# Pool set-up ordering, semaphore lifetime between phases, and step counting in the two layer norms

A Trainium2 kernel in raw Bass, reviewed for correctness before it was run.

## The reference

~~~python
import numpy as np
import jax
import jax.numpy as jnp
def _softmax(x, axis=-1):
    return jax.nn.softmax(x, axis=axis)
def _gelu(x):
    return jax.nn.gelu(x, approximate=True)
def _silu(x):
    return jax.nn.silu(x)
def _sigmoid(x):
    return jax.nn.sigmoid(x)
def _layernorm(x, axis=-1, eps=1e-05):
    m = jnp.mean(x, axis=axis, keepdims=True)
    v = jnp.var(x, axis=axis, keepdims=True)
    return (x - m) / jnp.sqrt(v + eps)
def _scatter_add(tgt, idx, src, axis=0):
    return tgt.at[idx].add(src)
def _segment_sum(src, seg, n):
    return jax.ops.segment_sum(src, seg, n)
kernel_name = 'mk_flamingo_gated_d2_seqx_r2_f53e9f'
def setup_inputs(seed: int=0):
    np.random.seed(seed)
    _w = jnp.asarray
    def _rec_inputs():
        import jax
        import jax.numpy as jnp
        _rk = jax.random.key(seed)
        x = 7.22e-05 + 1 * jax.random.normal(jax.random.fold_in(_rk, 1), (8, 512, 512), jnp.float32)
        _lenS = 512 - jax.random.randint(jax.random.fold_in(_rk, 7), (8,), 0, max(1, 512 // 4) + 1, jnp.int32)
        _lenS2 = 120 - jax.random.randint(jax.random.fold_in(_rk, 8), (8,), 0, max(1, 120 // 4) + 1, jnp.int32)
        _ctx_1024P = jax.random.normal(jax.random.fold_in(_rk, 11), (8, 16, 512), jnp.float32)
        _ctx_1024c = jax.random.dirichlet(jax.random.fold_in(_rk, 511), 0.3 * jnp.ones((16,), jnp.float32), (8, 120))
        _ctx_1024t = jnp.einsum('bsk,bkd->bsd', _ctx_1024c, _ctx_1024P)
        _ctx_1024t = _ctx_1024t * jax.lax.rsqrt(jnp.mean(jnp.square(_ctx_1024t)) + 1e-12) * 0.953939
        ctx_1024 = 4.13588e-05 + 0.999923 * (_ctx_1024t + 0.3 * jax.random.normal(jax.random.fold_in(_rk, 611), (8, 120, 512), jnp.float32))
        _validS = jnp.arange(512)[None, :] < _lenS[:, None]
        _validS2 = jnp.arange(120)[None, :] < _lenS2[:, None]
        _causal = jnp.tril(jnp.ones((512, 512), dtype=bool))
        mask_BxS2_ik0 = jnp.where(jnp.broadcast_to(_validS2[:, :], (8, 120)), 0, 1).astype(jnp.int32)
        _g = jax.random.normal(jax.random.fold_in(_rk, 9001), (2, 2), jnp.float32)
        _g = jnp.sign(_g) * jnp.maximum(jnp.abs(_g), 1.0) + (_g == 0) * 1.0
        g_xattn = _g[0]
        g_ffn = _g[1]
        return (x, ctx_1024, mask_BxS2_ik0, g_xattn, g_ffn)
    x, ctx_1024, mask_BxS2_ik0, g_xattn, g_ffn = _rec_inputs()
    def _L0_xattn_setup():
        import jax, jax.numpy as jnp
        import numpy as np
        D_MODEL = 512
        NUM_HEADS = 16
        D_K = D_MODEL // NUM_HEADS
        def _split_heads(x):
            B, S, _ = x.shape
            return x.reshape(B, S, NUM_HEADS, D_K).transpose(0, 2, 1, 3)
        key = jax.random.key(seed)
        ks = jax.random.split(key, 7)
        B, S = (4, 1024)
        scale = 1.0 / np.sqrt(D_MODEL)
        return {'Q': jax.random.normal(ks[0], (B, S, D_MODEL), dtype=jnp.float32), 'K': jax.random.normal(ks[1], (B, S, D_MODEL), dtype=jnp.float32), 'V': jax.random.normal(ks[2], (B, S, D_MODEL), dtype=jnp.float32), 'W_q': jax.random.normal(ks[3], (D_MODEL, D_MODEL), dtype=jnp.float32) * scale, 'W_k': jax.random.normal(ks[4], (D_MODEL, D_MODEL), dtype=jnp.float32) * scale, 'W_v': jax.random.normal(ks[5], (D_MODEL, D_MODEL), dtype=jnp.float32) * scale, 'W_o': jax.random.normal(ks[6], (D_MODEL, D_MODEL), dtype=jnp.float32) * scale}
    _L0_xattn_all = _L0_xattn_setup()
    _L0_xattn_in = {k: v for k, v in _L0_xattn_all.items() if k in ('W_q', 'W_k', 'W_v', 'W_o')}
    del _L0_xattn_all
    def _L0_ffn_setup():
        import jax, jax.numpy as jnp
        import numpy as np
        DM, NEXPERTS, SETS, ESIZE = (512, 32, 4, 32)
        B, S = (2, 4096)
        key = jax.random.key(seed)
        ks = jax.random.split(key, 7)
        sc = 0.02
        return {'x': jax.random.normal(ks[0], (B, S, DM), jnp.float32), 'Wc': jax.random.normal(ks[1], (DM, NEXPERTS, SETS), jnp.float32) * sc, 'bc': jax.random.normal(ks[2], (NEXPERTS, SETS), jnp.float32) * sc, 'W1': jax.random.normal(ks[3], (NEXPERTS, SETS, DM, ESIZE), jnp.float32) * sc, 'b1': jax.random.normal(ks[4], (NEXPERTS, SETS, ESIZE), jnp.float32) * sc, 'W2': jax.random.normal(ks[5], (NEXPERTS, SETS, DM, ESIZE), jnp.float32) * sc, 'b2': jax.random.normal(ks[6], (NEXPERTS, SETS, DM), jnp.float32) * sc}
    _L0_ffn_all = _L0_ffn_setup()
    _L0_ffn_in = {k: v for k, v in _L0_ffn_all.items() if k in ('Wc', 'bc', 'W1', 'b1', 'W2', 'b2')}
    del _L0_ffn_all
    def _L1_xattn_setup():
        import jax, jax.numpy as jnp
        import numpy as np
        D = 512
        H = 16
        HD = D // H
        def _split_heads(x):
            B, L, _ = x.shape
            return x.reshape(B, L, H, HD).transpose(0, 2, 1, 3)
        key = jax.random.key(seed)
        ks = jax.random.split(key, 12)
        B, Lq, Lk = (2, 1024, 1024)
        scale = 1.0 / np.sqrt(D)
        inp = {'query_input': jax.random.normal(ks[0], (B, Lq, D), jnp.float32), 'key_input': jax.random.normal(ks[1], (B, Lk, D), jnp.float32), 'value_input': jax.random.normal(ks[2], (B, Lk, D), jnp.float32), 'key_mask': jax.random.randint(ks[3], (B, Lk), 0, 2, jnp.int32), 'Wq': jax.random.normal(ks[4], (D, D), jnp.float32) * scale, 'bq': jnp.zeros((D,), jnp.float32), 'Wk': jax.random.normal(ks[5], (D, D), jnp.float32) * scale, 'bk': jnp.zeros((D,), jnp.float32), 'Wv': jax.random.normal(ks[6], (D, D), jnp.float32) * scale, 'bv': jnp.zeros((D,), jnp.float32), 'Wo': jax.random.normal(ks[7], (D, D), jnp.float32) * scale, 'bo': jnp.zeros((D,), jnp.float32)}
        return inp
    _L1_xattn_all = _L1_xattn_setup()
    _L1_xattn_in = {k: v for k, v in _L1_xattn_all.items() if k in ('Wq', 'bq', 'Wk', 'bk', 'Wv', 'bv', 'Wo', 'bo')}
    del _L1_xattn_all
    def _L1_ffn_setup():
        import jax, jax.numpy as jnp
        import numpy as np
        DIM = 512
        def _reference_tuple_inner(x, W_r, W_k, W_v, mu_r, mu_k):
            B, T, C = x.shape
            x_prev = jnp.concatenate([jnp.zeros((B, 1, C), x.dtype), x[:, :-1, :]], axis=1)
            xr = mu_r * x + (1.0 - mu_r) * x_prev
            xk = mu_k * x + (1.0 - mu_k) * x_prev
            r = jax.nn.sigmoid(jnp.einsum('btc,dc->btd', xr, W_r))
            k = jnp.einsum('btc,dc->btd', xk, W_k)
            k_act = jnp.square(jax.nn.relu(k))
            out = r * jnp.einsum('btc,dc->btd', k_act, W_v)
            new_state = x[:, -1, :]
            return (out, new_state)
        key = jax.random.key(seed)
        ks = jax.random.split(key, 6)
        B, T, C = (8, 1024, DIM)
        x = jax.random.normal(ks[0], (B, T, C), dtype=jnp.float32)
        s = 1.0 / np.sqrt(C)
        W_r = jax.random.uniform(ks[1], (C, C), jnp.float32, -s, s)
        W_k = jax.random.uniform(ks[2], (C, C), jnp.float32, -s, s)
        W_v = jax.random.uniform(ks[3], (C, C), jnp.float32, -s, s)
        mu_r = jax.random.uniform(ks[4], (C,), jnp.float32)
        mu_k = jax.random.uniform(ks[5], (C,), jnp.float32)
        return {'x': x, 'W_r': W_r, 'W_k': W_k, 'W_v': W_v, 'mu_r': mu_r, 'mu_k': mu_k}
    _L1_ffn_all = _L1_ffn_setup()
    _L1_ffn_in = {k: v for k, v in _L1_ffn_all.items() if k in ('W_r', 'W_k', 'W_v', 'mu_r', 'mu_k')}
    del _L1_ffn_all
    return {'x': x, 'ctx_1024': ctx_1024, 'mask_BxS2_ik0': mask_BxS2_ik0, 'g_xattn': g_xattn, 'g_ffn': g_ffn, 'L0_xattn_W_q': _L0_xattn_in['W_q'], 'L0_xattn_W_k': _L0_xattn_in['W_k'], 'L0_xattn_W_v': _L0_xattn_in['W_v'], 'L0_xattn_W_o': _L0_xattn_in['W_o'], 'L0_ffn_Wc': _L0_ffn_in['Wc'], 'L0_ffn_bc': _L0_ffn_in['bc'], 'L0_ffn_W1': _L0_ffn_in['W1'], 'L0_ffn_b1': _L0_ffn_in['b1'], 'L0_ffn_W2': _L0_ffn_in['W2'], 'L0_ffn_b2': _L0_ffn_in['b2'], 'L1_xattn_Wq': _L1_xattn_in['Wq'], 'L1_xattn_bq': _L1_xattn_in['bq'], 'L1_xattn_Wk': _L1_xattn_in['Wk'], 'L1_xattn_bk': _L1_xattn_in['bk'], 'L1_xattn_Wv': _L1_xattn_in['Wv'], 'L1_xattn_bv': _L1_xattn_in['bv'], 'L1_xattn_Wo': _L1_xattn_in['Wo'], 'L1_xattn_bo': _L1_xattn_in['bo'], 'L1_ffn_W_r': _L1_ffn_in['W_r'], 'L1_ffn_W_k': _L1_ffn_in['W_k'], 'L1_ffn_W_v': _L1_ffn_in['W_v'], 'L1_ffn_mu_r': _L1_ffn_in['mu_r'], 'L1_ffn_mu_k': _L1_ffn_in['mu_k']}
def reference(x, ctx_1024, mask_BxS2_ik0, g_xattn, g_ffn, L0_xattn_W_q, L0_xattn_W_k, L0_xattn_W_v, L0_xattn_W_o, L0_ffn_Wc, L0_ffn_bc, L0_ffn_W1, L0_ffn_b1, L0_ffn_W2, L0_ffn_b2, L1_xattn_Wq, L1_xattn_bq, L1_xattn_Wk, L1_xattn_bk, L1_xattn_Wv, L1_xattn_bv, L1_xattn_Wo, L1_xattn_bo, L1_ffn_W_r, L1_ffn_W_k, L1_ffn_W_v, L1_ffn_mu_r, L1_ffn_mu_k):
    import jax
    import jax.numpy as jnp
    def _L0_xattn_ref(Q, K, V, W_q, W_k, W_v, W_o):
        import jax, jax.numpy as jnp
        import numpy as np
        D_MODEL = 512
        NUM_HEADS = 16
        D_K = D_MODEL // NUM_HEADS
        def _split_heads(x):
            B, S, _ = x.shape
            return x.reshape(B, S, NUM_HEADS, D_K).transpose(0, 2, 1, 3)
        q = _split_heads(Q @ W_q.T)
        k = _split_heads(K @ W_k.T)
        v = _split_heads(V @ W_v.T)
        scores = jnp.einsum('bhqd,bhkd->bhqk', q, k) / jnp.sqrt(jnp.float32(D_K))
        probs = jax.nn.softmax(scores, axis=-1)
        out = jnp.einsum('bhqk,bhkd->bhqd', probs, v)
        B, H, S, dk = out.shape
        out = out.transpose(0, 2, 1, 3).reshape(B, S, H * dk)
        return out @ W_o.T
    def _L0_ffn_ref(x, Wc, bc, W1, b1, W2, b2):
        import jax, jax.numpy as jnp
        import numpy as np
        DM, NEXPERTS, SETS, ESIZE = (512, 32, 4, 32)
        B, S = (2, 4096)
        b, s, d = x.shape
        g = Wc.shape[1]
        grouped = x.reshape(b, s // g, g, d)
        logits = jnp.einsum('bntd,des->bntes', grouped, Wc) + bc
        tie = jnp.linspace(0.0, 1e-06, g, dtype=x.dtype).reshape(-1, 1, 1)
        logits = logits + tie
        perm = (logits == jnp.max(logits, axis=-3, keepdims=True)).astype(x.dtype)
        permuted = jnp.einsum('bntd,bntes->bnesd', grouped, perm)
        inner = jax.nn.relu(jnp.einsum('bnesd,esdf->bnesf', permuted, W1) + b1)
        result_permuted = jnp.einsum('bnesf,esdf->bnesd', inner, W2) + b2
        result = jnp.einsum('bnesd,bntes->bntd', result_permuted, perm)
        return result.reshape(b, s, d)
    def _L1_xattn_ref(query_input, key_input, value_input, key_mask, Wq, bq, Wk, bk, Wv, bv, Wo, bo):
        import jax, jax.numpy as jnp
        import numpy as np
        D = 512
        H = 16
        HD = D // H
        def _split_heads(x):
            B, L, _ = x.shape
            return x.reshape(B, L, H, HD).transpose(0, 2, 1, 3)
        B = query_input.shape[0]
        q = _split_heads(query_input @ Wq.T + bq)
        k = _split_heads(key_input @ Wk.T + bk)
        v = _split_heads(value_input @ Wv.T + bv)
        scores = jnp.einsum('bhqd,bhkd->bhqk', q, k) / jnp.sqrt(jnp.float32(HD))
        mask = key_mask[:, None, None, :]
        scores = jnp.where(mask == 0, jnp.float32(-1e+30), scores)
        attn = jax.nn.softmax(scores, axis=-1)
        ctx = jnp.einsum('bhqk,bhkd->bhqd', attn, v)
        ctx = ctx.transpose(0, 2, 1, 3).reshape(B, -1, D)
        return ctx @ Wo.T + bo
    def _L1_ffn_ref(x, W_r, W_k, W_v, mu_r, mu_k):
        import jax, jax.numpy as jnp
        import numpy as np
        DIM = 512
        def _reference_tuple_inner(x, W_r, W_k, W_v, mu_r, mu_k):
            B, T, C = x.shape
            x_prev = jnp.concatenate([jnp.zeros((B, 1, C), x.dtype), x[:, :-1, :]], axis=1)
            xr = mu_r * x + (1.0 - mu_r) * x_prev
            xk = mu_k * x + (1.0 - mu_k) * x_prev
            r = jax.nn.sigmoid(jnp.einsum('btc,dc->btd', xr, W_r))
            k = jnp.einsum('btc,dc->btd', xk, W_k)
            k_act = jnp.square(jax.nn.relu(k))
            out = r * jnp.einsum('btc,dc->btd', k_act, W_v)
            new_state = x[:, -1, :]
            return (out, new_state)
        return _reference_tuple_inner(x, W_r, W_k, W_v, mu_r, mu_k)[0]
    x = x + jnp.tanh(g_xattn[0]) * _L0_xattn_ref(_layernorm(x, axis=-1), ctx_1024, ctx_1024, L0_xattn_W_q, L0_xattn_W_k, L0_xattn_W_v, L0_xattn_W_o)
    x = x + jnp.tanh(g_ffn[0]) * _L0_ffn_ref(_layernorm(x, axis=-1), L0_ffn_Wc, L0_ffn_bc, L0_ffn_W1, L0_ffn_b1, L0_ffn_W2, L0_ffn_b2)
    x = x + jnp.tanh(g_xattn[1]) * _L1_xattn_ref(_layernorm(x, axis=-1), ctx_1024, ctx_1024, mask_BxS2_ik0, L1_xattn_Wq, L1_xattn_bq, L1_xattn_Wk, L1_xattn_bk, L1_xattn_Wv, L1_xattn_bv, L1_xattn_Wo, L1_xattn_bo)
    x = x + jnp.tanh(g_ffn[1]) * _L1_ffn_ref(_layernorm(x, axis=-1), L1_ffn_W_r, L1_ffn_W_k, L1_ffn_W_v, L1_ffn_mu_r, L1_ffn_mu_k)
    return x
_drawn_inputs = setup_inputs
def setup_inputs(seed=0):
    import zlib
    import numpy as np
    out = dict(_drawn_inputs(seed))
    spreads = {'g_ffn': (-1.0, 0.6),
     'L1_xattn_bq': (0.0, 0.355),
     'L1_xattn_bk': (0.0, 2.0),
     'L1_xattn_bv': (0.0, 0.1),
     'L1_xattn_bo': (0.0, 0.1)}
    factors = {'L0_ffn_b1': 30.245, 'L1_ffn_W_r': 3.919, 'L1_ffn_mu_r': 8.0}
    for name, (base, spread) in spreads.items():
        noise = np.random.default_rng([zlib.crc32(name.encode()), seed]).standard_normal(out[name].shape)
        drawn = base * np.exp(spread * noise) if base else spread * noise
        out[name] = jnp.asarray(drawn.astype(out[name].dtype))
    for name, factor in factors.items():
        out[name] = (out[name] * factor).astype(out[name].dtype)
    return out
~~~

## The kernel before

This version failed with a data race:

~~~text
RaceCondition: Serialization hazard (Pool instruction with Q7 core 0 writing SBUF partitions 96-111 then Pool instruction with Q7 core 6 writing SBUF partitions 96-111): the earlier instruction is Pool instruction #9 and engine Pool is only synchronized with Pool instructions through #8 when the current instruction issues; two Q7 cores both reading, or both writing, the same 16 SBUF partitions at the same time can corrupt data and hang the Pool engine (seen on trn2 hardware). Make the Pool engine wait for the earlier instruction's completion before it issues the current one.
Earlier instruction:
I-1062 :  PL Memset wait:S[a0_fchain]>=3 out=[dt.float32@a0_ks_set+184320:[[1920, 1], [1, 1920]]] mode=Const constant=1065353216 
Current instruction:
I-1063 :  PL Memset out=[dt.float32@a0_mhalf_set:[[4, 128], [1, 4]]] mode=Const constant=3204448256 
~~~

Parts that the change does not touch are left out, as marked.

~~~python
from contextlib import ExitStack
import concourse.bass as bass
import numpy as np
from concourse import mybir
ALU = mybir.AluOpType
ACT = mybir.ActivationFunctionType
AX = mybir.AxisListType
F32 = mybir.dt.float32
F32R = mybir.dt.float32r
I32 = mybir.dt.int32
P = 128
B, T, D = 8, 512, 512
S2 = 120
H, DK = 16, 32
C = D // P
NT = T // P
HJ = P // DK
ES, EF, G = 128, 32, 32
NG = B * T // G
GB = T // G
GT = P // G
NTILE = B * NT
EJ = P // EF
EK = ES // EJ
EPS = 1e-5
SCALE = 1.0 / float(np.sqrt(np.float32(DK)))
BIG = 1e30
RG = 2
RING = 8
STACK = 3 * DK + 1
def f(ap):
    return ap.bitcast(F32)
class Steps:
    def __init__(self, eng, sem, base=0):
        self.eng, self.sem, self.base, self.n = eng, sem, base, 0
    def link(self, ins):
        ins.then_inc(self.sem, 1)
        self.n += 1
        self.eng.wait_ge(self.sem, self.base + self.n)
def tools(nc, ctx):
    def sb(name, shape, dt=F32):
        return ctx.enter_context(nc.sbuf_tensor(name, shape, dt))
    def banks(*names):
        return {n: ctx.enter_context(nc.psum_tensor(n, [P, 512], F32)) for n in names}
    def sem(name):
        return ctx.enter_context(nc.semaphore(name))
    return sb, banks, sem
def three_passes(pe, out, lhs, rhs):
    for c in range(C):
        (ah, al), (bh, bl) = lhs(c), rhs(c)
        pe.matmul(out, ah, bh, start=(c == 0), stop=False)
        pe.matmul(out, ah, bl, start=False, stop=False)
        last = pe.matmul(out, al, bh, start=False, stop=(c == C - 1))
    return last
def keys_and_values(nc, ctx_t, weights, biases, kh_d, kl_d, v_d):
    N = B * S2
    HALF = N // 2
    with ExitStack() as ctx:
        sb, banks, sem = tools(nc, ctx)
        raw = sb("kv_raw", [P, 4, C, D])
        wh, wl = sb("kv_wh", [P, 4, C, D], F32R), sb("kv_wl", [P, 4, C, D], F32R)
        craw = sb("kv_craw", [P, C, N])
        ch, cl = sb("kv_ch", [P, C, N], F32R), sb("kv_cl", [P, C, N], F32R)
# ... lines 64 to 170 left out
class Uses:
    def __init__(self, before, turn, last):
        self.before, self.turn, self.last = before, turn, last
    def n(self, i, kind, k):
        names = self.before if i is None else self.last if isinstance(i, int) and i == B - 1 else self.turn
        at = [x for x, name in enumerate(names) if name == kind][k]
        return at if i is None else i * len(self.turn) + (len(self.before) + at)
def attention(nc, lay, io):
    route, merge = lay == 0, lay == 1
    if route:
        TP = Uses(["ln1"] * 2, ["ln1"] * 2 + ["bc"] * 2 + ["ln2"] * 2 + ["bd"] * 2,
                  ["bc"] * 2 + ["ln2"] * 2 + ["bd"] * 2)
        PJ = Uses(["q"] * 2, ["pv"] * 2 + ["q"] * 2 + ["o"] * 2, ["pv"] * 2 + ["o"] * 2)
        SM = Uses([], ["sum", "logits"], ["sum", "logits"])
    else:
        TP = Uses(["ln1"] * 2, ["ln1"] * 2 + ["bc"] * 2, ["bc"] * 2)
        PJ = Uses(["merge", "merge", "q", "q"], ["merge", "pv", "merge", "pv", "q", "q", "o", "o"],
                  ["pv", "pv", "o", "o"])
        SM = Uses([], ["sum"], ["sum"])
    SC = Uses(["max"] * 8, ["score"] * 8 + ["max"] * 8, ["score"] * 8)
    MT = Uses(["mt"], ["mt"], [])
    with ExitStack() as ctx:
        sb, banks, sem = tools(nc, ctx)
        n_ = lambda s: f"a{lay}_{s}"
        wqh, wql = sb(n_("wqh"), [P, C, D], F32R), sb(n_("wql"), [P, C, D], F32R)
        woh, wol = sb(n_("woh"), [P, C, D], F32R), sb(n_("wol"), [P, C, D], F32R)
        ident, mhalf = sb(n_("ident"), [P, P]), sb(n_("mhalf"), [P, NT])
        gate = sb(n_("gate"), [P, 2])
        x2 = sb(n_("x2"), [P, 2, NT, D])
        xn = sb(n_("xn"), [P, NT, D])
        stats, mv = sb(n_("stats"), [P, NT, 6]), sb(n_("mv"), [P, NT, 2])
        ve, rstd = sb(n_("ve"), [P, 2, NT]), sb(n_("rstd"), [P, 2, NT])
        xth, xtl = sb(n_("xth"), [P, C, T], F32R), sb(n_("xtl"), [P, C, T], F32R)
        qh, ql = sb(n_("qh"), [P, C, T], F32R), sb(n_("ql"), [P, C, T], F32R)
        qs = sb(n_("qs"), [STACK, H, T], F32R)
        ks = sb(n_("ks"), [STACK, H, S2], F32R)
        kbd = sb(n_("kbd"), [P, C, HJ * S2], F32R)
        v = sb(n_("v"), [S2, D])
        pick = sb(n_("pick"), [S2, HJ, DK])
        bc = sb(n_("bc"), [P, C, P])
        pr = sb(n_("pr"), [S2, RING, T])
        mx, mt = sb(n_("mx"), [P, NT, H]), sb(n_("mt"), [H, T], F32R)
        rs = sb(n_("rs"), [P, T])
        pvs, ao = sb(n_("pvs"), [P, C, T]), sb(n_("ao"), [P, 2, T])
        ath, atl = sb(n_("ath"), [P, C, T], F32R), sb(n_("atl"), [P, C, T], F32R)
        if route:
            wch, wcl = sb(n_("wch"), [P, C, ES], F32R), sb(n_("wcl"), [P, C, ES], F32R)
            bcol, tie = sb(n_("bcol"), [P, 1]), sb(n_("tie"), [P, G])
            lg, gmax = sb(n_("lg"), [P, T]), sb(n_("gmax"), [P, GB])
# ... lines 220 to 222 left out
        else:
# ... lines 224 to 226 left out
            mall_f = pr[:, :, :].rearrange("p h t -> p (h t)")[:, 0:B * S2]
            rows_, ones = sb(n_("rows"), [DK + 1, 2 * D], F32R), sb(n_("ones"), [DK + 1, P], F32R)
            mrow = rows_[0:1, 0:B * S2].rearrange("p (b s) -> p b s", b=B)
            bo = rows_[DK:DK + 1, :].rearrange("p (a n) -> p a n", a=2)
            bo_raw = xn[DK:DK + 1, 0, :]
            mall = sb(n_("mall"), [S2, B])
            kscale, kbias, kcur = sb(n_("kscale"), [S2, B]), sb(n_("kbias"), [S2, B]), sb(n_("kcur"), [S2, 2])
# ... lines 234 to 239 left out
        free = {k: sem(n_("free_" + k)) for k in bank}
        x_in, x_st = sem(n_("x_in")), sem(n_("x_st"))
        k_in, kbd_in, v_in = sem(n_("k_in")), sem(n_("kbd_in")), sem(n_("v_in"))
        w_in = [sem(n_(f"w_in{i}")) for i in range(3)]
        c_in = sem(n_("c_in"))
        w_hi, w_lo, const = sem(n_("w_hi")), sem(n_("w_lo")), sem(n_("const"))
        ve_done, rstd_done = sem(n_("ve_done")), sem(n_("rstd_done"))
        xn1, xn2 = sem(n_("xn1")), sem(n_("xn2"))
        xt_hi, q_hi, a_hi, a_lo = sem(n_("xt_hi")), sem(n_("q_hi")), sem(n_("a_hi")), sem(n_("a_lo"))
        q_stacked, m_stacked = sem(n_("q_stacked")), sem(n_("m_stacked"))
        exps, dchain, fchain = sem(n_("exps")), sem(n_("dchain")), sem(n_("fchain"))
        if route:
            xn_st, perm_st = sem(n_("xn_st")), sem(n_("perm_st"))
            bd_st = [sem(n_(f"bd_st{i}")) for i in range(2)]
            permed = sem(n_("permed"))
        else:
            kcur_done = sem(n_("kcur_done"))
            rp_in, permb_in = [sem(n_(f"rp_in{i}")) for i in range(2)], sem(n_("permb_in"))
        LN_STEPS = 2
        last_turn = lambda i: isinstance(i, int) and i == B - 1
        def xt_base(i, which):
            per = 2 * C if route else C
            if which == 1:
                return 0 if i is None else C + per * i
            return C + per * i + (0 if last_turn(i) else C)
        with nc.Block() as block:
            @block.sync
            def _(sp):
                rows = lambda w: w.rearrange("(c p) n -> p c n", p=P)
                sp.dma_start(x2[:, 0], rows(io["wq"])).then_inc(w_in[0], 16)
                sp.dma_start(x2[:, 1], rows(io["wo"])).then_inc(w_in[1], 16)
                n_const = 2
                sp.dma_start(gate[:, 0:1], io["gate"].partition_broadcast(P)).then_inc(c_in, 16)
                sp.dma_start(gate[:, 1:2], io["gate_before"].partition_broadcast(P)).then_inc(c_in, 16)
                if route:
                    sp.dma_start(xn[:, 0, :].rearrange("p (c n) -> p c n", c=C), rows(io["wc"])).then_inc(w_in[2], 16)
# ... lines 276 to 286 left out
                def load_x(j):
                    sp.dma_start(x2[:, j % 2], io["x"][j].rearrange("(t p) d -> p t d", p=P)).then_inc(x_in, 16)
                def load_keys(j):
                    cols = bass.ds(j * S2, S2)
                    for r, k in enumerate((io["kh"], io["kl"], io["kh"])):
                        sp.dma_start(f(ks[r * DK:(r + 1) * DK]), k.rearrange("(h p) s -> p h s", p=DK)[:, :, cols])\
                          .then_inc(k_in, 16)
                def load_max_keys(j):
                    cols = bass.ds(j * S2, S2)
                    src = io["kh"].rearrange("(c j p) s -> j p c s", p=DK, j=HJ)
                    for a in range(HJ):
                        sp.dma_start(f(kbd[a * DK:(a + 1) * DK, :, a * S2:(a + 1) * S2]), src[a][:, :, cols])\
                          .then_inc(kbd_in, 16)
                def load_v(j):
# ... lines 301 to 307 left out
                def stack_queries(i, j):
                    for k in range(2):
                        sp.wait_ge(free[f"pj{k}"], PJ.n(i, "q", 1) + 1)
                    for r, q in enumerate((qh, qh, ql)):
                        for a in range(HJ):
                            sp.dma_start(f(qs[r * DK:(r + 1) * DK]).rearrange("p (c a) t -> p c a t", a=HJ)[:, :, a],
                                         f(q[a * DK:(a + 1) * DK])).then_inc(q_stacked, 16)
                def stack_max(i):
                    sp.wait_ge(free["x"], MT.n(i, "mt", 0) + 1)
                    for h in range(H):
                        sp.dma_start(f(qs[3 * DK:STACK, h]), f(mt[h:h + 1, :])).then_inc(m_stacked, 16)
                sp.wait_ge(w_lo, 2 * C + (1 if route else 1))
                load_x(0)
# ... lines 321 to 376 left out
                else:
                    with sp.Fori(0, B - 1) as i:
                        turn(i)
                turn(B - 1)
                sp.wait_ge(x_st, 16 * B)
                if route:
                    sp.wait_ge(xn_st, 16 * B)
                    sp.wait_ge(perm_st, 16 * B)
                    for k in range(2):
                        sp.wait_ge(bd_st[k], 16 * B * NT // 2)
            @block.gpsimd
            def _(pool):
                steps = Steps(pool, fchain)
                steps.link(pool.memset(ident[:, :], 0.0))
                steps.link(pool.affine_select(out=ident[:, :], in_=ident[:, :], compare_op=ALU.not_equal, fill=1.0,
                                              base=0, pattern=[[-1, P]], channel_multiplier=1))
                steps.link(pool.memset(f(kbd[:, :, :]), 0.0))
                pool.memset(f(ks[3 * DK:STACK]), 1.0)
                pool.memset(mhalf[:, :], -0.5)
                steps.link(pool.memset(pick[:, :, :], 0.0))
                for g in range(HJ):
                    steps.link(pool.memset(pick[:, g].rearrange("p (a b) -> p a b", b=HJ)[:, :, g:g + 1], 1.0))
                steps.link(pool.memset(bc[:, :, :], 0.0))
                for g in range(C):
                    view = bc[:, g].rearrange("p (j i) -> p j i", i=DK)
                    steps.link(pool.affine_select(out=view, in_=view, compare_op=ALU.not_equal, fill=1.0, base=-g,
                                                  pattern=[[-DK, HJ], [0, DK]], channel_multiplier=1))
                if route:
                    steps.link(pool.memset(gmask[:, :], 0.0))
                    for a in range(GT):
                        steps.link(pool.memset(gmask[a * G:(a + 1) * G, a:a + 1], 1.0))
                else:
                    pool.memset(f(ones[:, :]), 1.0)
                pool.drain().then_inc(const, 1)
                def power(done, which, count):
                    pool.wait_ge(ve_done, count + 1)
                    pool.tensor_tensor(rstd[:, which, :], ve[:, which, :], mhalf[:, :], ALU.pow).then_inc(rstd_done, 1)
                per = 2 if route else 1
                power(rstd_done, 0, 0)
# ... lines 416 to 506 left out
            def _(dve):
                steps = Steps(dve, dchain)
                for i, (hi, lo, raw) in enumerate(((wqh, wql, x2[:, 0]), (woh, wol, x2[:, 1]))):
                    for c in range(C):
# ... lines 511 to 514 left out
                    dve.tensor_tensor(wcl[:, :, :], xn[:, 0, :].rearrange("p (c n) -> p c n", c=C), f(wch[:, :, :]),
                                      ALU.subtract).then_inc(w_lo, 1)
                else:
                    dve.tensor_scalar(mrow, mall_i[0:1].rearrange("a (b s) -> a b s", b=B), 0.0, -BIG,
                                      ALU.is_equal, ALU.mult)
                    steps.link(dve.tensor_scalar(mall_f, mall_i, 0.0, None, ALU.is_equal))
                    steps.link(dve.tensor_reduce(mall[:, :], mall_f.rearrange("p (b s) -> p b s", b=B), AX.X,
                                                 ALU.min))
                    steps.link(dve.tensor_scalar(mall[:, :], mall[:, :], BIG, -BIG, ALU.mult, ALU.add))
                    steps.link(dve.tensor_scalar(kbias[:, :], mcol_i[:, :], 0.0, None, ALU.is_equal))
                    steps.link(dve.tensor_scalar(kscale[:, :], kbias[:, :], -SCALE, SCALE, ALU.mult, ALU.add))
                    steps.link(dve.tensor_tensor(kbias[:, :], kbias[:, :], mall[:, :], ALU.mult))
                    dve.tensor_tensor(bo[:, 1, :], bo_raw, f(bo[:, 0, :]), ALU.subtract).then_inc(w_lo, 1)
                dve.wait_ge(const, 1)
                LN1, LN2, LOG = LN_STEPS, (LN_STEPS if route else 0), (1 if route else 0)
                TURN = LN1 + LN2 + LOG
                def norm(steps, x, which, count, done):
                    dve.nop()
                    for t in range(NT):
                        ins = dve.bn_stats(stats[:, t, :], x[:, t, :])
                    steps.link(ins)
                    for t in range(NT):
                        ins = dve.bn_aggr(mv[:, t, :], stats[:, t, :])
                    steps.link(ins)
                    dve.tensor_scalar(ve[:, which, :], mv[:, :, 1], EPS, None, ALU.add).then_inc(ve_done, 1)
                    dve.wait_ge(rstd_done, count + 1)
                    for t in range(NT):
                        dve.tensor_scalar(xn[:, t, :], x[:, t, :], mv[:, t, 0:1], rstd[:, which, t:t + 1],
                                          ALU.subtract, ALU.mult).then_inc(done, 1)
                def merged(i, j, t):
                    dve.wait_ge(full[f"pj{t % 2}"], PJ.n(i, "merge", t // 2) + 1)
                    xt = x2[:, j % 2, t]
                    dve.scalar_tensor_tensor(out=xt, in0=bank[f"pj{t % 2}"][:, :], scalar=gate[:, 1:2], in1=xt,
                                             op0=ALU.mult, op1=ALU.add).then_inc(free[f"pj{t % 2}"], 1)
                def transposed(i, which):
                    kind = "ln1" if which == 1 else "ln2"
                    for c in range(C):
                        dve.wait_ge(xt_hi, xt_base(i, which) + c + 1)
                        dve.tensor_tensor(xtl[:, c], bank[f"tp{c % 2}"][:, :], f(xth[:, c]), ALU.subtract)\
                           .then_inc(free[f"tp{c % 2}"], 1)
                def queries(i, j, ms):
                    for m in ms:
                        dve.wait_ge(q_hi, C * j + m + 1)
                        src, dst = bank[f"pj{m % 2}"][:, :], ql[:, m]
                        if merge:
                            ins = dve.scalar_tensor_tensor(out=dst, in0=src, scalar=bq[:, m:m + 1], in1=f(qh[:, m]),
                                                           op0=ALU.add, op1=ALU.subtract)
                        else:
                            ins = dve.tensor_tensor(dst, src, f(qh[:, m]), ALU.subtract)
                        ins.then_inc(free[f"pj{m % 2}"], 1)
                def maxima(i, k):
                    m, t = k // NT, k % NT
                    dve.wait_ge(full[f"sc{k % 2}"], SC.n(i, "max", k // 2) + 1)
                    dve.tensor_reduce(mx[:, t, m * HJ:(m + 1) * HJ],
                                      bank[f"sc{k % 2}"][:, 0:HJ * S2].rearrange("p (a s) -> p a s", a=HJ), AX.X,
                                      ALU.max).then_inc(free[f"sc{k % 2}"], 1)
                dve.wait_ge(x_in, 16)
                if merge:
                    for t in range(NT):
# ... lines 574 to 581 left out
                BEFORE = steps.n
                def turn(i):
                    last = last_turn(i)
                    steps = Steps(dve, dchain, BEFORE + TURN * i)
                    per = 2 if route else 1
                    if not last:
                        j = i + 1
                        dve.wait_ge(x_in, 16 * (j + 1))
                        if merge:
                            for t in range(NT):
# ... lines 592 to 619 left out
                    if route:
# ... lines 621 to 630 left out
                        dve.wait_ge(free["sm"], SM.n(i, "logits", 0) + 1)
                        steps.link(dve.tensor_reduce(gmax[:, :], grouped(lg[:, :]), AX.X, ALU.max))
                        if not (isinstance(i, int) and i == 0):
                            dve.wait_ge(perm_st, 16 * i)
# ... lines 635 to 637 left out
                        for t in range(NT):
                            dve.wait_ge(full[f"tp{t % 2}"], TP.n(i, "bd", t // 2) + 1)
                            count = NT // 2 * i + t // 2
                            if not (isinstance(count, int) and count == 0):
                                dve.wait_ge(bd_st[t % 2], 16 * count)
                            dve.tensor_tensor(bd[:, t % 2],
                                              bank[f"tp{t % 2}"][:, 0:ES].unsqueeze(2).broadcast_to([P, ES, GT]),
# ... lines 645 to 650 left out
            def _(pe):
# ... lines 652 to 717 left out
                def turn(i):
                    last_ = last_turn(i)
                    def score(h):
                        pe.wait_ge(free[f"sc{h % 2}"], SC.n(i, "score", h // 2))
                        pe.matmul(bank[f"sc{h % 2}"][0:S2, :], ks[:, h, :], qs[:, h, :], start=True, stop=True)\
                          .then_inc(full[f"sc{h % 2}"], 1)
                    def values(g):
# ... lines 725 to 730 left out
                        for a in range(HJ):
                            ins = pe.matmul(bank["sm"][a * DK:(a + 1) * DK, :], pick[:, g, :],
                                            pr[:, (HJ * g + a) % RING, :], start=(g == 0), stop=(g == C - 1),
                                            skip_group_check=True)
                        if g == C - 1:
                            ins.then_inc(full["sm"], 1)
                        for a in range(HJ):
                            h = HJ * g + a
                            ins = pe.matmul(bank[f"pj{g % 2}"][a * DK:(a + 1) * DK, :], v[:, h * DK:(h + 1) * DK],
                                            pr[:, h % RING, :], start=True, stop=True)
                        ins.then_inc(full[f"pj{g % 2}"], 1)
                    def spread(g):
                        pe.wait_ge(free[f"tp{g % 2}"], TP.n(i, "bc", g // 2))
# ... lines 744 to 777 left out
                    for t in range(NT):
                        pe.wait_ge(free[f"pj{t % 2}"], PJ.n(i, "o", t // 2))
                        out, cols = bank[f"pj{t % 2}"][:, :], slice(t * P, (t + 1) * P)
                        if merge:
                            pe.matmul(out, ones[DK:DK + 1, :], bo[:, 0, :], start=True, stop=False)
                            pe.matmul(out, ones[DK:DK + 1, :], bo[:, 1, :], start=False, stop=False)
                        for m in range(C):
                            pe.matmul(out, ath[:, m, cols], woh[:, m, :], start=(route and m == 0), stop=False)
                            pe.matmul(out, ath[:, m, cols], wol[:, m, :], start=False, stop=False)
                            ins = pe.matmul(out, atl[:, m, cols], woh[:, m, :], start=False, stop=(m == C - 1))
                            if m == C - 1:
                                ins.then_inc(full[f"pj{t % 2}"], 1)
                            if not last_:
                                max_tile(i, i + 1, NT * t + m)
# ... lines 792 to 807 left out
def experts(nc, io):
    XQ = NTILE // 4
    NG4, NW = 4, 2
    WG = EK // 4
    with ExitStack() as outer:
        inner = outer.enter_context(nc.sbuf_tensor("e_inner", [P, EK, NG], F32))
        with ExitStack() as ctx:
            sb, banks, sem = tools(nc, ctx)
            bd = sb("e_bd", [P, NTILE, ES * GT], F32R)
            gt = sb("e_gt", [P, ES, NG])
# ... lines 818 to 827 left out
            GU, WU = NTILE // NG4, WG // NW
            with nc.Block() as block:
# ... lines 830 to 887 left out
                def _(pe):
                    for q in range(4):
                        pe.wait_ge(bd_in[q], 16)
                    with pe.Fori(0, C) as c:
# ... lines 892 to 902 left out
                        for w in range(WG):
                            k = w % NW
                            pe.wait_ge(free[f"e_h{k}"], WU * c + w // NW)
                            for b in range(4):
                                for a in range(EJ):
                                    e = (4 * w + b) * EJ + a
                                    ins = pe.matmul(bank[f"e_h{k}"][a * EF:(a + 1) * EF, b * NG:(b + 1) * NG],
                                                    w1[:, e, :], gt[:, e, :], start=True, stop=True,
                                                    skip_group_check=True)
                            ins.then_inc(full[f"e_h{k}"], 1)
        with ExitStack() as ctx:
            sb, banks, sem = tools(nc, ctx)
            diag = sb("o_diag", [P, 2, 4, EJ, NG])
            w2 = sb("o_w2", [P, 2, 4, D])
# ... lines 917 to 922 left out
            NE = 16
            TURNS = WG // 2
# ... lines 925 to 996 left out
                            pe.wait_ge(w2_in[s], 16 * (u + 1))
                            for e in range(NE):
                                k = e % 8
                                pe.wait_ge(free[k], 4 * u + 2 * s + e // 8)
                                pe.matmul(bank[names[k]][:, :], diag[:, s, e // EJ, e % EJ, :], w2[:, s, e // EJ, :],
                                          start=True, stop=True).then_inc(full[k], 1)
def feed_forward(nc, io):
    TP = Uses(["t"] * 2, ["t"] * 2, [])
    last_turn = lambda i: isinstance(i, int) and i == B - 1
    with ExitStack() as ctx:
        sb, banks, sem = tools(nc, ctx)
        wh, wl = sb("f_wh", [P, 3, C, D], F32R), sb("f_wl", [P, 3, C, D], F32R)
        ident, mhalf = sb("f_ident", [P, P]), sb("f_mhalf", [P, NT])
        mu, gate = sb("f_mu", [P, 2, C]), sb("f_gate", [P, 1])
        x2 = sb("f_x2", [P, 2, NT, D])
        xn = sb("f_xn", [P, NT, D])
        stats, mv = sb("f_stats", [P, NT, 6]), sb("f_mv", [P, NT, 2])
        ve, rstd = sb("f_ve", [P, NT]), sb("f_rstd", [P, NT])
        xt, dif = sb("f_xt", [P, C, T + 1]), sb("f_dif", [P, C, T])
        mix = sb("f_mix", [P, 2, 2, T])
        xm = [[sb(f"f_xm{a}{b}", [P, C, T], F32R) for b in "hl"] for a in "kr"]
        ka, kk = sb("f_ka", [P, 2, T]), sb("f_kk", [P, 2, T])
        kh, kl = sb("f_kh", [P, C, T], F32R), sb("f_kl", [P, C, T], F32R)
        th, tmp = sb("f_th", [P, NT, D]), sb("f_tmp", [P, 2, D])
        names = [f"f_{a}{b}" for a in "tkrv" for b in range(2)]
        bank = banks(*names)
        full, free = {k: sem(k + "_full") for k in names}, {k: sem(k + "_free") for k in names}
        w_in, c_in, x_in, x_st = [sem(f"f_w_in{i}") for i in range(3)], sem("f_c_in"), sem("f_x_in"), sem("f_x_st")
        w_hi, w_lo, const, gated = sem("f_w_hi"), sem("f_w_lo"), sem("f_const"), sem("f_gated")
        ve_done, rstd_done, xn_done = sem("f_ve_done"), sem("f_rstd_done"), sem("f_xn_done")
        mixed, mix_hi, mix_lo = ([sem(f"f_{n}{a}") for a in "kr"] for n in ("mixed", "mix_hi", "mix_lo"))
        squared, k_hi, k_lo = sem("f_squared"), sem("f_k_hi"), sem("f_k_lo")
        dchain, out_done = sem("f_dchain"), sem("f_out_done")
        with nc.Block() as block:
            @block.sync
            def _(sp):
                raws = (x2[:, 0], x2[:, 1], xn[:, :, :])
                for i in range(3):
                    sp.dma_start(raws[i], io["w"][i].rearrange("(c p) n -> p c n", p=P)).then_inc(w_in[i], 16)
                for i in range(2):
                    sp.dma_start(mu[:, i, :], io["mu"][i]).then_inc(c_in, 16)
                sp.dma_start(gate[:, :], io["gate"].partition_broadcast(P)).then_inc(c_in, 16)
                sp.wait_ge(w_lo, 3 * C)
                def load_x(j):
                    sp.dma_start(x2[:, j % 2], io["x"][j].rearrange("(t p) d -> p t d", p=P)).then_inc(x_in, 16)
                load_x(0)
                def turn(i):
                    if not last_turn(i):
                        sp.wait_ge(x_st, 16 * i)
                        load_x(i + 1)
                    sp.wait_ge(out_done, NT * (i + 1))
                    sp.dma_start(io["out"][i].rearrange("(t p) d -> p t d", p=P), x2[:, i % 2]).then_inc(x_st, 16)
                with sp.Fori(0, B - 1) as i:
                    turn(i)
                turn(B - 1)
                sp.wait_ge(x_st, 16 * B)
            @block.gpsimd
            def _(pool):
                steps = Steps(pool, dchain)
                steps.link(pool.memset(ident[:, :], 0.0))
                pool.affine_select(out=ident[:, :], in_=ident[:, :], compare_op=ALU.not_equal, fill=1.0, base=0,
                                   pattern=[[-1, P]], channel_multiplier=1)
                pool.memset(mhalf[:, :], -0.5)
                pool.memset(xt[:, :, 0:1], 0.0)
                pool.drain().then_inc(const, 1)
                def power(j):
                    pool.wait_ge(ve_done, j + 1)
                    pool.tensor_tensor(rstd[:, :], ve[:, :], mhalf[:, :], ALU.pow).then_inc(rstd_done, 1)
                def mixes(j, a):
                    for c in range(C):
                        pool.wait_ge(mix_hi[a], C * j + c + 1)
                        pool.tensor_tensor(xm[a][1][:, c], mix[:, a, c % 2], f(xm[a][0][:, c]), ALU.subtract)\
                            .then_inc(mix_lo[a], 1)
                power(0)
                mixes(0, 0)
                mixes(0, 1)
                def turn(i):
                    for m in range(C):
                        pool.wait_ge(free[f"f_k{m % 2}"], 2 * i + m // 2 + 1)
                        if m >= 2:
# ... lines 1077 to 1130 left out
                        for k in range(2):
                            act.wait_ge(free[f"f_v{k}"], 2 * i)
                        act.activation(th[:, t], bank[f"f_r{t % 2}"][:, :], ACT.Tanh, scale=0.5)\
                           .then_inc(free[f"f_r{t % 2}"], 1)
                    if not last_turn(i):
                        mixes(i + 1, 1)
                with act.Fori(0, B - 1) as i:
                    turn(i)
                turn(B - 1)
            @block.vector
            def _(dve):
                raws = (x2[:, 0], x2[:, 1], xn[:, :, :])
                for i in range(3):
                    for c in range(C):
                        dve.wait_ge(w_hi, C * i + c + 1)
                        dve.tensor_tensor(wl[:, i, c], raws[i][:, c], f(wh[:, i, c]), ALU.subtract).then_inc(w_lo, 1)
                dve.wait_ge(const, 1)
                steps = Steps(dve, dchain, 1)
                dve.wait_ge(gated, 1)
                steps.link(dve.tensor_scalar(gate[:, :], gate[:, :], 0.5, None, ALU.mult))
                def norm(steps, x, j):
                    dve.nop()
                    for t in range(NT):
                        ins = dve.bn_stats(stats[:, t, :], x[:, t, :])
                    steps.link(ins)
                    for t in range(NT):
                        ins = dve.bn_aggr(mv[:, t, :], stats[:, t, :])
                    steps.link(ins)
                    dve.tensor_scalar(ve[:, :], mv[:, :, 1], EPS, None, ALU.add).then_inc(ve_done, 1)
                    dve.wait_ge(rstd_done, j + 1)
                    for t in range(NT):
                        dve.tensor_scalar(xn[:, t, :], x[:, t, :], mv[:, t, 0:1], rstd[:, t:t + 1],
                                          ALU.subtract, ALU.mult).then_inc(xn_done, 1)
                def mixes(steps, i, j, a):
                    for c in range(C):
                        if a == 0:
                            dve.wait_ge(free[f"f_t{c % 2}"], TP.n(i, "t", c // 2) + 1)
                            steps.link(dve.tensor_tensor(dif[:, c], xt[:, c, 1:T + 1], xt[:, c, 0:T], ALU.subtract))
                        if c >= 2:
                            dve.wait_ge(mix_lo[a], C * j + c - 1)
                        dve.scalar_tensor_tensor(out=mix[:, a, c % 2], in0=dif[:, c], scalar=mu[:, a, c:c + 1],
                                                 in1=xt[:, c, 0:T], op0=ALU.mult, op1=ALU.add).then_inc(mixed[a], 1)
                dve.wait_ge(x_in, 16)
                dve.wait_ge(c_in, 48)
                norm(steps, x2[:, 0], 0)
                mixes(steps, None, 0, 0)
                mixes(steps, None, 0, 1)
                BEFORE, TURN = 1 + steps.n, 2 + C + NT
                def turn(i):
                    steps = Steps(dve, dchain, BEFORE + TURN * i)
                    for m in range(C):
                        dve.wait_ge(k_hi, C * i + m + 1)
                        dve.tensor_tensor(kl[:, m], kk[:, m % 2], f(kh[:, m]), ALU.subtract).then_inc(k_lo, 1)
                    if not last_turn(i):
                        dve.wait_ge(x_in, 16 * (i + 2))
                        norm(steps, x2[:, (i + 1) % 2], i + 1)
                        mixes(steps, i, i + 1, 0)
                        for k in range(2):
                            dve.wait_ge(full[f"f_r{k}"], 2 * i + 2)
                        mixes(steps, i, i + 1, 1)
                    for t in range(NT):
                        dve.wait_ge(free[f"f_r{t % 2}"], 2 * i + t // 2 + 1)
                        dve.wait_ge(full[f"f_v{t % 2}"], 2 * i + t // 2 + 1)
                        dve.scalar_tensor_tensor(out=tmp[:, t % 2], in0=th[:, t], scalar=1.0,
                                                 in1=bank[f"f_v{t % 2}"][:, :], op0=ALU.add, op1=ALU.mult)\
                           .then_inc(free[f"f_v{t % 2}"], 1)
                        dve.wait_ge(free[f"f_v{t % 2}"], 2 * i + t // 2 + 1)
                        xt_ = x2[:, i % 2, t]
                        dve.scalar_tensor_tensor(out=xt_, in0=tmp[:, t % 2], scalar=gate[:, 0:1], in1=xt_,
                                                 op0=ALU.mult, op1=ALU.add).then_inc(out_done, 1)
                TURN = 2 + C
                with dve.Fori(0, B - 1) as i:
                    turn(i)
                turn(B - 1)
            @block.tensor
            def _(pe):
                pe.wait_ge(const, 1)
                pe.wait_ge(w_lo, 3 * C)
                def transposes(i):
                    pe.wait_ge(xn_done, NT * (1 if i is None else i + 2))
                    for c in range(C):
                        pe.wait_ge(free[f"f_t{c % 2}"], TP.n(i, "t", c // 2))
                        for t in range(NT):
                            last = pe.transpose(bank[f"f_t{c % 2}"][:, t * P:(t + 1) * P],
                                                xn[:, t, c * P:(c + 1) * P], ident[:, :])
                        last.then_inc(full[f"f_t{c % 2}"], 1)
                transposes(None)
                def turn(i):
# ... lines 1219 to 1244 left out
def build(nc, a, out):
    def dram(name, shape, dt=F32):
        return nc.dram_tensor(name, shape, dt).ap()
    N = B * S2
# ... lines 1249 to 1266 left out
def kernel(**inputs):
# ... lines 1268 to 1288 left out
    for name, value in arrays.items():
        feed["in_" + name] = np.ascontiguousarray(value)
        aps[name] = nc.dram_tensor("in_" + name, value.shape, mybir.dt.from_np(value.dtype), kind="ExternalInput").ap()
    out = nc.dram_tensor("out", (B, T, D), F32, kind="ExternalOutput").ap()
    build(nc, aps, out)
    return run_bass_kernel_spmd(nc, [feed], core_ids=[0]).results[0]["out"]
~~~

## The change

The change makes the Pool engine wait between set-up instructions that cover different partition ranges, so that no two Q7 cores work on the same 16 partitions at once. Each phase now allocates its semaphores directly and, when it closes, clears and frees them together, followed by an all-engine barrier. The layer norms put a counted one-column memset in front of the `bn_stats` and `bn_aggr` groups in place of a `nop`. In the feed-forward phase Pool and Vector get separate chain semaphores, and the second load of x waits for the first.

~~~diff
--- before.py
+++ after.py
@@ -29,22 +29,31 @@
 RING = 8
 STACK = 3 * DK + 1
 def f(ap):
     return ap.bitcast(F32)
+LN_STEPS = 4
 class Steps:
     def __init__(self, eng, sem, base=0):
         self.eng, self.sem, self.base, self.n = eng, sem, base, 0
-    def link(self, ins):
+    def count(self, ins):
         ins.then_inc(self.sem, 1)
         self.n += 1
+    def link(self, ins):
+        self.count(ins)
         self.eng.wait_ge(self.sem, self.base + self.n)
 def tools(nc, ctx):
     def sb(name, shape, dt=F32):
         return ctx.enter_context(nc.sbuf_tensor(name, shape, dt))
     def banks(*names):
         return {n: ctx.enter_context(nc.psum_tensor(n, [P, 512], F32)) for n in names}
+    sems = []
     def sem(name):
-        return ctx.enter_context(nc.semaphore(name))
+        sems.append(nc.alloc_semaphore(name=name))
+        return sems[-1]
+    def clear():
+        nc.clear_and_free_semaphores(sems)
+        nc.all_engine_barrier()
+    ctx.callback(clear)
     return sb, banks, sem
 def three_passes(pe, out, lhs, rhs):
     for c in range(C):
         (ah, al), (bh, bl) = lhs(c), rhs(c)
@@ -198,8 +207,9 @@
         gate = sb(n_("gate"), [P, 2])
         x2 = sb(n_("x2"), [P, 2, NT, D])
         xn = sb(n_("xn"), [P, NT, D])
         stats, mv = sb(n_("stats"), [P, NT, 6]), sb(n_("mv"), [P, NT, 2])
+        mark = sb(n_("mark"), [P, 1])
         ve, rstd = sb(n_("ve"), [P, 2, NT]), sb(n_("rstd"), [P, 2, NT])
         xth, xtl = sb(n_("xth"), [P, C, T], F32R), sb(n_("xtl"), [P, C, T], F32R)
         qh, ql = sb(n_("qh"), [P, C, T], F32R), sb(n_("ql"), [P, C, T], F32R)
         qs = sb(n_("qs"), [STACK, H, T], F32R)
@@ -254,9 +264,8 @@
             permed = sem(n_("permed"))
         else:
             kcur_done = sem(n_("kcur_done"))
             rp_in, permb_in = [sem(n_(f"rp_in{i}")) for i in range(2)], sem(n_("permb_in"))
-        LN_STEPS = 2
         last_turn = lambda i: isinstance(i, int) and i == B - 1
         def xt_base(i, which):
             per = 2 * C if route else C
             if which == 1:
@@ -390,10 +399,10 @@
                 steps.link(pool.memset(ident[:, :], 0.0))
                 steps.link(pool.affine_select(out=ident[:, :], in_=ident[:, :], compare_op=ALU.not_equal, fill=1.0,
                                               base=0, pattern=[[-1, P]], channel_multiplier=1))
                 steps.link(pool.memset(f(kbd[:, :, :]), 0.0))
-                pool.memset(f(ks[3 * DK:STACK]), 1.0)
-                pool.memset(mhalf[:, :], -0.5)
+                steps.link(pool.memset(f(ks[3 * DK:STACK]), 1.0))
+                steps.link(pool.memset(mhalf[:, :], -0.5))
                 steps.link(pool.memset(pick[:, :, :], 0.0))
                 for g in range(HJ):
                     steps.link(pool.memset(pick[:, g].rearrange("p (a b) -> p a b", b=HJ)[:, :, g:g + 1], 1.0))
                 steps.link(pool.memset(bc[:, :, :], 0.0))
@@ -528,12 +537,13 @@
                 dve.wait_ge(const, 1)
                 LN1, LN2, LOG = LN_STEPS, (LN_STEPS if route else 0), (1 if route else 0)
                 TURN = LN1 + LN2 + LOG
                 def norm(steps, x, which, count, done):
-                    dve.nop()
+                    steps.count(dve.memset(mark[:, :], 0.0))
                     for t in range(NT):
                         ins = dve.bn_stats(stats[:, t, :], x[:, t, :])
                     steps.link(ins)
+                    steps.count(dve.memset(mark[:, :], 0.0))
                     for t in range(NT):
                         ins = dve.bn_aggr(mv[:, t, :], stats[:, t, :])
                     steps.link(ins)
                     dve.tensor_scalar(ve[:, which, :], mv[:, :, 1], EPS, None, ALU.add).then_inc(ve_done, 1)
@@ -1010,8 +1020,9 @@
         mu, gate = sb("f_mu", [P, 2, C]), sb("f_gate", [P, 1])
         x2 = sb("f_x2", [P, 2, NT, D])
         xn = sb("f_xn", [P, NT, D])
         stats, mv = sb("f_stats", [P, NT, 6]), sb("f_mv", [P, NT, 2])
+        mark = sb("f_mark", [P, 1])
         ve, rstd = sb("f_ve", [P, NT]), sb("f_rstd", [P, NT])
         xt, dif = sb("f_xt", [P, C, T + 1]), sb("f_dif", [P, C, T])
         mix = sb("f_mix", [P, 2, 2, T])
         xm = [[sb(f"f_xm{a}{b}", [P, C, T], F32R) for b in "hl"] for a in "kr"]
@@ -1025,9 +1036,9 @@
         w_hi, w_lo, const, gated = sem("f_w_hi"), sem("f_w_lo"), sem("f_const"), sem("f_gated")
         ve_done, rstd_done, xn_done = sem("f_ve_done"), sem("f_rstd_done"), sem("f_xn_done")
         mixed, mix_hi, mix_lo = ([sem(f"f_{n}{a}") for a in "kr"] for n in ("mixed", "mix_hi", "mix_lo"))
         squared, k_hi, k_lo = sem("f_squared"), sem("f_k_hi"), sem("f_k_lo")
-        dchain, out_done = sem("f_dchain"), sem("f_out_done")
+        dchain, fchain, out_done = sem("f_dchain"), sem("f_fchain"), sem("f_out_done")
         with nc.Block() as block:
             @block.sync
             def _(sp):
                 raws = (x2[:, 0], x2[:, 1], xn[:, :, :])
@@ -1041,8 +1052,9 @@
                     sp.dma_start(x2[:, j % 2], io["x"][j].rearrange("(t p) d -> p t d", p=P)).then_inc(x_in, 16)
                 load_x(0)
                 def turn(i):
                     if not last_turn(i):
+                        sp.wait_ge(x_in, 16 * (i + 1))
                         sp.wait_ge(x_st, 16 * i)
                         load_x(i + 1)
                     sp.wait_ge(out_done, NT * (i + 1))
                     sp.dma_start(io["out"][i].rearrange("(t p) d -> p t d", p=P), x2[:, i % 2]).then_inc(x_st, 16)
@@ -1051,13 +1063,13 @@
                 turn(B - 1)
                 sp.wait_ge(x_st, 16 * B)
             @block.gpsimd
             def _(pool):
-                steps = Steps(pool, dchain)
+                steps = Steps(pool, fchain)
                 steps.link(pool.memset(ident[:, :], 0.0))
                 pool.affine_select(out=ident[:, :], in_=ident[:, :], compare_op=ALU.not_equal, fill=1.0, base=0,
                                    pattern=[[-1, P]], channel_multiplier=1)
-                pool.memset(mhalf[:, :], -0.5)
+                steps.link(pool.memset(mhalf[:, :], -0.5))
                 pool.memset(xt[:, :, 0:1], 0.0)
                 pool.drain().then_inc(const, 1)
                 def power(j):
                     pool.wait_ge(ve_done, j + 1)
@@ -1144,16 +1156,17 @@
                     for c in range(C):
                         dve.wait_ge(w_hi, C * i + c + 1)
                         dve.tensor_tensor(wl[:, i, c], raws[i][:, c], f(wh[:, i, c]), ALU.subtract).then_inc(w_lo, 1)
                 dve.wait_ge(const, 1)
-                steps = Steps(dve, dchain, 1)
+                steps = Steps(dve, dchain)
                 dve.wait_ge(gated, 1)
                 steps.link(dve.tensor_scalar(gate[:, :], gate[:, :], 0.5, None, ALU.mult))
                 def norm(steps, x, j):
-                    dve.nop()
+                    steps.count(dve.memset(mark[:, :], 0.0))
                     for t in range(NT):
                         ins = dve.bn_stats(stats[:, t, :], x[:, t, :])
                     steps.link(ins)
+                    steps.count(dve.memset(mark[:, :], 0.0))
                     for t in range(NT):
                         ins = dve.bn_aggr(mv[:, t, :], stats[:, t, :])
                     steps.link(ins)
                     dve.tensor_scalar(ve[:, :], mv[:, :, 1], EPS, None, ALU.add).then_inc(ve_done, 1)
@@ -1174,9 +1187,9 @@
                 dve.wait_ge(c_in, 48)
                 norm(steps, x2[:, 0], 0)
                 mixes(steps, None, 0, 0)
                 mixes(steps, None, 0, 1)
-                BEFORE, TURN = 1 + steps.n, 2 + C + NT
+                BEFORE = steps.n
                 def turn(i):
                     steps = Steps(dve, dchain, BEFORE + TURN * i)
                     for m in range(C):
                         dve.wait_ge(k_hi, C * i + m + 1)
@@ -1197,9 +1210,9 @@
                         dve.wait_ge(free[f"f_v{t % 2}"], 2 * i + t // 2 + 1)
                         xt_ = x2[:, i % 2, t]
                         dve.scalar_tensor_tensor(out=xt_, in0=tmp[:, t % 2], scalar=gate[:, 0:1], in1=xt_,
                                                  op0=ALU.mult, op1=ALU.add).then_inc(out_done, 1)
-                TURN = 2 + C
+                TURN = LN_STEPS + C
                 with dve.Fori(0, B - 1) as i:
                     turn(i)
                 turn(B - 1)
             @block.tensor
~~~

## The check

The check is the build for the chip, then a run in the instruction-level simulator with its race detector on. The run must end, and the outputs must be finite and agree with the reference within bounds. The ways it can end:

A. it passes
B. a data race: two accesses to the same memory (SBUF, PSUM or DRAM) that nothing orders, a PSUM bank conflict among them
C. a semaphore race: a wait that different increments can meet, or an increment or clear that is not ordered with a wait and can change what the wait sees
D. deadlock or hang: instructions wait on each other for ever, whether the build finds the cycle, the simulator stops, or the run times out
E. NaN or inf turns up in an output or on the way
F. wrong values: finite, but they differ from the reference by more than the check allows
G. a read of memory that was never written or still holds another tile's data, or an access out of bounds
H. the build refuses the kernel: no space, an operand or instruction that the hardware rules do not allow, or a check of the builder such as low-precision accumulation
I. the chip stops the program with an error

## The review, before the run

**Reported hazard.** The `ks[3 * DK:STACK]` memset covers one partition starting at 96, so core 0 serves it. The `mhalf` memset covers 128 partitions, so core 6 serves 96-111.
- Both are now `steps.link(...)`, and `link` waits for its own increment before the next Pool instruction. The preceding `kbd` memset was already linked.
- The later Pool set-up that starts off partition 0, `gmask[a * G:(a + 1) * G, ...]`, is linked each time.
- The unlinked `ones` memset starts at partition 0, so its core mapping matches the full-height `power` that follows.
- The GPSIMD reference asks for such a completion wait when a Pool instruction reads partitions that a different core wrote in the preceding one; for two writes, as here, it is the error message that asks for it.

**Feed-forward Pool.** `affine_select`, `mhalf` and `xt[:, :, 0:1]` all cover 128 partitions from 0, so each core keeps its own slice.
- `mhalf` is linked before `power` reads it.
- `ident` and `xt` column 0 reach PE and DVE through `pool.drain().then_inc(const, 1)`.

**dchain in feed-forward.** Pool has moved to `fchain`, so the DVE base drops from 1 to 0.
- Before the loop: 1 for the gate, 4 for the norm, 4 for `mixes(..., 0)`, giving `BEFORE = steps.n` = 9.
- A non-last trip adds 4 + C = 8, which matches `TURN = LN_STEPS + C`. Trip i starts at 9 + 8i.
- The last trip links nothing. `TURN` is assigned before the first call of `turn`.

**dchain in attention.** Each norm now gives four increments: mark, stats, mark, aggr.
- The route layer has 4 + 4 + 1 = 9 per trip; the merge layer has 4. `TURN = LN1 + LN2 + LOG` follows the global `LN_STEPS`.
- The last trip skips LN1 but starts from its own base, so its waits stay exact.
- An uncounted memset would not matter; a counted one is included in `n`, so the wait after `bn_stats` needs both increments. All of them come from DVE in order.

**mark.** Only DVE writes it and nobody reads it. Successive writes are separated by the stats or aggr wait. It adds four bytes per partition. The visible route tiles come to about 199,000 bytes, so the addition is small against the space left.

**x_in in feed-forward.** Without the new wait, loads 0 and 1 could be in flight together on one semaphore, and `dve.wait_ge(x_in, 16)` could be met by a mixture. The DMA page describes this failure.
- `sp.wait_ge(x_in, 16 * (i + 1))` closes it at i = 0.
- Later trips were already ordered through `out_done`.
- The wait depends only on a load already issued, so it adds no cycle.
- In attention, `stack_queries` waits on released q banks, which depend on x having arrived. The order of calls there is not shown.

**x2 reuse.** `x_st >= 16 * i` frees the slot before `load_x(i + 1)`, and the final `x_st` wait is 16·B.

**Semaphore clearing.** `ctx.callback(clear)` is registered first, so it runs last, after the block has ended. The barrier after the clear keeps the next phase from incrementing early.
- The clear also needs every engine and DMA of the phase to be finished. SP waits for its stores, and load semaphores have consumers.
- The ordering of compute engines rests on the barrier at the end of `nc.Block()`. The old run reused SBUF from the key/value phase without complaint up to Pool instruction #9, which fits that reading.

**Numerics.** No arithmetic changed: the memsets touch only scratch, and set-up values are the same.

**Least trust.** The phase-exit clear, because its first half depends on the block's closing barrier. Next come the unshown Pool instructions in attention and `experts`, which the previous run never reached. A partition-offset Pool instruction next to a full-height one there would repeat the same hazard.

Chances: A 0.53, B 0.17, C 0.13, D 0.04, E 0.02, F 0.05, G 0.02, H 0.03, I 0.01.

Forecast: A.

## The result

The version passed the check.

## Why

**The reported Pool pair.** `ks[3 * DK:STACK]` is one partition, 96; in the error's words, core 0 wrote partitions 96-111 there and then core 6 wrote the same partitions for `mhalf`, with no wait between them. Both memsets are now `steps.link(...)`. `link` calls `count` and then `self.eng.wait_ge(self.sem, self.base + self.n)`, so the `ks` memset must complete before Pool issues `mhalf`. The earlier failure decides this place: the same two lines stood unlinked and were reported. The `kbd` memset before them was already linked; it is the third link, which matches `wait:S[a0_fchain]>=3` in the message. Using `count` alone on the `ks` memset would have raised the semaphore with no wait on it, and by the message's rule the pair would race again (not run).

**Feed-forward chain.** Pool now uses `Steps(pool, fchain)`, so in the lines shown nothing but Vector raises `dchain`, and `Steps(dve, dchain)` starts at 0.
- The gate gives 1, the first norm 4 and `mixes(..., 0)` gives 4, so `BEFORE = steps.n` is 9.
- Each trip but the last adds 4 + C = 8, which is `TURN = LN_STEPS + C`.
- Had the old base of 1 stayed, the gate's `link` would wait for 2 with one increment made, and Vector would stop there (not run).

**Attention chain.** A norm now gives four increments, and `LN_STEPS = 4` feeds `TURN`: 9 with routing, 4 with merging. With `LN_STEPS` left at 2, `TURN` with routing would be 5. At trip 1 the wait after `bn_stats` would ask for BEFORE + 7 when BEFORE + 9 had been reached, so `bn_aggr` could start too early (not run).

**The `mark` memsets.** `count` raises the semaphore and `n` together. If only the semaphore rose, the memset alone could meet the wait that stands for the last `bn_stats` (not run).

**Two loads on `x_in`.** `sp.wait_ge(x_in, 16 * (i + 1))` holds load 1 until load 0 has landed. Without it, at trip 0 `x_st` is waited for at 0 and both loads can be in flight on one semaphore. At later trips `out_done` already orders them, because Vector waits for `x_in` at `16 * (i + 2)` before its output steps of that trip.

**Semaphores between phases.** `ctx.callback(clear)` is registered before the tiles are entered, so it runs last when the phase closes, after its `nc.Block()` has ended. `nc.all_engine_barrier()` after the clear keeps an engine from raising a reallocated semaphore before the clear reaches it. SP's final store waits, such as `sp.wait_ge(x_st, 16 * B)`, keep stores from incrementing after it.

**Not settled.** No run leaves out one piece at a time. The earlier run stopped at the Pool pair, so it does not show whether the memsets in place of `nop`, the explicit clear, the `x_in` wait or the new link on the feed-forward `mhalf` were needed. That the end of `nc.Block()` orders all engines before the clear is borne out only by the pass. The order of calls in left-out lines likewise rests on the pass.

## On a chip

The tool message says the Q7 core clash was seen on trn2 hardware, and the GPSIMD Engine Reference of the Trainium skill says consecutive Pool instructions do not synchronise the cores, so the new waits matter on a chip too. No run on a chip is shown: real engine and DMA timing, and the accuracy of the chip's own arithmetic, remain open.

## The review in hindsight

The forecast of A was right. Two steps decided it: reading `link` as a completion wait on both memsets of the reported pair, and recounting the chain with real numbers (9 + 8i in feed-forward, 9 and 4 per trip in attention).

There is one weak inference. "The old run reused SBUF from the key/value phase without complaint up to Pool instruction #9, which fits that reading" goes beyond the message: the tile names `a0_ks_set` and `a0_mhalf_set` place the two instructions in the layer-0 attention, but the message says nothing about where its count starts or which addresses were reused. The closing barrier of `nc.Block()` should have been left as an open assumption, which the last paragraph of the review in effect does.

The line "An uncounted memset would not matter" is also stated without support. The review never asks what replacing `nop` with a real Vector instruction is for.

## What to carry to other kernels

When a counted step is added to a helper or a semaphore is split between engines, recount the base, the count before the loop and the count per trip together, including the last trip. Two DMAs in flight on one semaphore can meet each other's waits where a wait asks for less than their total (`c_in` is waited for at its full 48), so there hold the second until the first has its full 16, or give each its own semaphore.
